# A change to a kernel

A Trainium2 kernel in raw Bass for eight cores. Each change is traced through the code before it is run; then its result is given, and at the end why.

## The inputs

From the reference program:

~~~python
kernel_name = 'mk_adaln_d1_jaxref_1024_45a2c3'
~~~

The reference program's inputs, by name, type and shape, before any split over the cores:

~~~text
L0_attn_X: float32 [8, 2048, 1024]
L0_attn_Wq: float32 [1024, 1024]
L0_attn_Wk: float32 [1024, 1024]
L0_attn_Wv: float32 [1024, 1024]
L0_attn_W_G: float32 [1024, 1024]
L0_attn_W_O: float32 [1024, 1024]
L0_ffn_W1: float32 [1024, 4096]
L0_ffn_b1: float32 [4096]
L0_ffn_quantum_phases: float32 [4096]
L0_ffn_quantum_weights_real: float32 [4096]
L0_ffn_quantum_weights_imag: float32 [4096]
L0_ffn_W2: float32 [4096, 1024]
L0_ffn_b2: float32 [1024]
L0_c: float32 [8, 1024]
L0_wmod: float32 [1024, 6144]
~~~

## The kernel

This version passes the check below. Parts that the changes do not touch are left out, as marked.

~~~python
import numpy as np
import ml_dtypes
from contextlib import ExitStack
import concourse.bass as bass
import concourse.mybir as mybir
from concourse.bass_utils import run_bass_kernel_spmd
F32 = mybir.dt.float32
BF16 = mybir.dt.bfloat16
AF = mybir.ActivationFunctionType
ALU = mybir.AluOpType
AX = mybir.AxisListType
S, D, H, DH = 2048, 1024, 8, 128
# ... lines 13 to 20 left out
def host_constants():
    cst = {}
    cst["id_bf"] = np.eye(128, dtype=np.float32).astype(ml_dtypes.bfloat16)
# ... lines 24 to 37 left out
N_X = len(STREAM)
STREAM += [("x2", i) for i in range(16)]
ITEM = {key: i for i, key in enumerate(STREAM)}
MODSEG = {"sa": 0, "ca": 1, "ga": 2, "sb": 3, "cb": 4, "gb": 5}
COLUMN = {key: i for i, key in enumerate([(nm, k) for nm in ("ga", "sb", "cb", "gb") for k in range(8)])}
def stream_table():
    slot, nth, behind = [], [], {}
    count, last = [0] * 8, [None] * 8
    for i in range(len(STREAM)):
        s = i % 8 if i < N_EARLY else (i - N_EARLY) % 4 if i < N_X + 8 else (i - N_X) % 2
        slot.append(s)
        nth.append(count[s])
        if last[s] is not None:
            behind[i] = last[s]
        count[s] += 1
        last[s] = i
    return slot, nth, behind
def row_slot_table():
    place = {}
    for k in range(8):
        place[("ga", k)] = k
        place[("wo", k)] = k if k < 4 else k + 4
    for nm in ("sb", "cb"):
        for k in range(8):
            place[(nm, k)] = (0, 1, 8, 9)[k % 4]
    for k in range(8):
        place[("gb", k)] = (2, 3, 0, 1, 0, 1, 8, 9)[k]
    table, count = {}, [0] * 12
    for key, slot in place.items():
        table[key] = (slot, count[slot])
        count[slot] += 1
    return table
WO_DVE, WO_POOL = (4, 5, 0, 2, 6), (1, 3, 7)
# ... lines 71 to 77 stand in the diff
    order = [("hT", 0, dk) for dk in range(8)] + [("vg", 0, j) for j in range(16)]
# ... lines 79 to 100 stand in the diff
    wide = order.index(("wo", 3, 7)) + 1
    for t in range(NT):
        if t > 0:
            order += [("w1", t, fk) for fk in range(32)]
        if t == 0:
            order += [("w2", 0, m) for m in range(8)]
        else:
            for m in range(8):
                order.append(("w2", t, m))
    table, count = {}, [0] * 8
    for i, key in enumerate(order):
        b = i % 8 if i < first else (i - first) % 3 if i < wide else (i - wide + 3) % 8
        table[key] = (b, count[b])
        count[b] += 1
    return table, order
def build_program():
    nc = bass.Bass("TRN2", target_bir_lowering=False)
    X_h = nc.dram_tensor("L0_attn_X", [S, D], F32, kind="ExternalInput").ap()
    Wq_h = nc.dram_tensor("Wq_by_head", [D, D], F32, kind="ExternalInput").ap()
    Wk_h = nc.dram_tensor("Wk_by_head", [D, D], F32, kind="ExternalInput").ap()
    Wv_h = nc.dram_tensor("L0_attn_Wv", [D, D], F32, kind="ExternalInput").ap()
    Wg_h = nc.dram_tensor("L0_attn_W_G", [D, D], F32, kind="ExternalInput").ap()
    Wo_h = nc.dram_tensor("L0_attn_W_O", [D, D], F32, kind="ExternalInput").ap()
    W1_h = nc.dram_tensor("L0_ffn_W1", [D, DFF], F32, kind="ExternalInput").ap()
    W2_h = nc.dram_tensor("L0_ffn_W2", [DFF, D], F32, kind="ExternalInput").ap()
    vec_h = nc.dram_tensor("vecs", [128, 128], F32, kind="ExternalInput").ap()
    b2_h = nc.dram_tensor("L0_ffn_b2", [1, D], F32, kind="ExternalInput").ap()
    c_h = nc.dram_tensor("c_row", [1, D], F32, kind="ExternalInput").ap()
    wmT_h = nc.dram_tensor("wmod_T", [6 * D, D], F32, kind="ExternalInput").ap()
    cst_h = {}
    for name, arr in host_constants().items():
        dt = BF16 if arr.dtype == ml_dtypes.bfloat16 else F32
        cst_h[name] = nc.dram_tensor(name, list(arr.shape), dt, kind="ExternalInput").ap()
# ... lines 134 to 143 left out
    wo = at("wo", 65536, [128, 8, 1024], BF16)
    v_sb = at("v_sb", 81920, [128, 4, 1024], BF16)
    g_sb = at("g_sb", 90112, [128, 4, 1024], BF16)
    gT = [at(f"gT{i}", 98304 + 8192 * i, [128, 8, 512], BF16) for i in range(2)]
# ... lines 148 to 152 left out
    A = 131072
# ... lines 154 to 163 left out
    gated = [at(f"gated{i}", A + 27648 + 1024 * i, [128, 4, 128], BF16) for i in range(3)]
# ... lines 165 to 186 left out
    C = 208896
    id_bf = at("id_bf_sb", C, [128, 128], BF16)
# ... lines 189 to 220 left out
    banks, order = bank_table()
    with ExitStack() as ctx:
        def sem(name):
            return ctx.enter_context(nc.semaphore(name))
        psum = [ctx.enter_context(nc.psum_tensor(f"pb{i}", [128, 512], F32)) for i in range(8)]
# ... lines 226 to 255 left out
        s_v = sem("s_dve_chain")
        s_full = [sem(f"s_bank{i}_full") for i in range(8)]
        s_free = [sem(f"s_bank{i}_copied") for i in range(8)]
        s_qarg = sem("s_quantum_args")
        s_qsin = sem("s_quantum_sines")
        s_silu = sem("s_silu_done")
        s_lnv = sem("s_ln_var_ready")
        s_lns = sem("s_ln_std_ready")
        s_qdone = sem("s_quantum_done")
        s_bcol = sem("s_second_mod_columns")
        s_wg = [sem(f"s_wg{k}_loaded") for k in range(8)]
        s_wqk = [sem(f"s_wqk_head{h}_loaded") for h in range(8)]
        s_w1 = [sem(f"s_w1q{q}_loaded") for q in range(4)]
        s_w2 = [sem(f"s_w2q{q}_loaded") for q in range(4)]
        s_sc = sem("s_scores_mm")
        s_ktp = sem("s_kT_mm")
        s_mask = sem("s_scores_masked")
        s_ktm = sem("s_kT_copied")
        s_kv = sem("s_kv_mm")
        s_m3 = sem("s_m123_ready")
        s_m4 = sem("s_m4_ready")
        s_mb = sem("s_mb_cast")
        s_mp = sem("s_mp_cast")
        s_av = sem("s_av_mm")
        s_gsq = sem("s_gn_squares")
        s_gstd = sem("s_gn_std")
        s_gated = sem("s_gated_ready")
        s_xl = [sem(f"s_xres{i}_loaded") for i in range(3)]
        s_st = [sem(f"s_xres{i}_stored") for i in range(3)]
        s_l2v = sem("s_ln2_var_ready")
        s_l2s = sem("s_ln2_std_ready")
        s_sin = sem("s_sin_ready")
# ... lines 288 to 293 stand in the diff
            eng.wait_ge(s_full[b], u + 1)
        def wait_copied(eng, key):
            b, u = banks[key]
            eng.wait_ge(s_free[b], u + 1)
        def bank(key):
            return psum[banks[key][0]]
        def sem_full(key):
            return s_full[banks[key][0]]
        def sem_copied(key):
            return s_free[banks[key][0]]
        with nc.Block("blk") as blk:
            @blk.sync
            def _(sync):
                def issue(key):
                    kind, k = key
                    i = ITEM[key]
                    dst = slots[slot_of[i]]
                    if kind in MODSEG:
                        src = wmT_h[MODSEG[kind] * 1024 + k * 128:MODSEG[kind] * 1024 + (k + 1) * 128, :]
                    elif kind == "x":
                        src = X_h[k * 128:(k + 1) * 128, :]
                    else:
                        for e in (2 * k, 2 * k + 1):
                            sync.wait_ge(s_st[e % 3], 16 * (e // 3 + 1))
                        src = x2_h[k * 128:(k + 1) * 128, :]
                    if i in behind:
                        sync.wait_ge(s_cons, behind[i] + 1)
                    sync.dma_start(dst[:, :], src).then_inc(s_ld[slot_of[i]], 16)
                def res_load(n):
                    e = n % 32
                    rows, cs = slice((e // 2) * 128, (e // 2 + 1) * 128), slice((e % 2) * 512, (e % 2 + 1) * 512)
                    if n >= 32:
                        sync.wait_ge(s_st[e % 3], 16 * (e // 3 + 1))
                        src = x2_h[rows, cs]
                    else:
                        src = X_h[rows, cs]
                    sync.dma_start(xres[n % 3][:, :], src).then_inc(s_xl[n % 3], 16)
                def res_store(n):
                    e = n % 32
                    rows, cs = slice((e // 2) * 128, (e // 2 + 1) * 128), slice((e % 2) * 512, (e % 2 + 1) * 512)
                    if n < 32:
                        wait_copied(sync, ("wo", e // 8, e % 8))
                        dst = x2_h[rows, cs]
                    else:
                        sync.wait_ge(s_outr, e + 1)
                        dst = out_h[rows, cs]
                    sync.dma_start(dst, xres[n % 3][:, :]).then_inc(s_st[n % 3], 16)
                    if 3 <= n + 2 < 64:
                        sync.wait_ge(s_st[(n - 1) % 3], 16 * ((n - 1) // 3 + 1))
                        res_load(n + 2)
                def transposed(tt):
                    for c in range(4):
                        last = ("x", 4 * tt + c) if tt < 4 else ("x2", 4 * (tt - 4) + c)
# ... lines 347 to 352 stand in the diff
                    first_x(c)
                for key in STREAM[:N_EARLY]:
                    issue(key)
                for k in range(8):
                    if k == 4:
                        sync.wait_ge(s_x0n, 4)
                    sync.dma_start(wvf[k][:, :], Wv_h[k * 128:(k + 1) * 128, :]).then_inc(s_wvf[k], 16)
                for c in range(4):
                    issue(("x", 4 + c))
# ... lines 362 to 369 stand in the diff
                transposed(2)
# ... lines 371 to 389 stand in the diff
                            issue(("x2", 4 * t + 4 + c))
                    for m in range(8):
                        if t < 3 and m == 0:
                            wait_full(sync, ("w1", t, 31))
                            transposed(5 + t)
                        res_store(32 + 8 * t + m)
                for i in range(3):
                    sync.wait_ge(s_st[i], 16 * len(range(i, 64, 3)))
            @blk.gpsimd
            def _(gpsimd):
                def head_weights(h):
                    for dst, src in ((wq, Wq_h), (wk, Wk_h)):
                        gpsimd.dma_start(dst[:, h, :, :], src[h * 128:(h + 1) * 128, :]
                                         ).then_inc(s_wqk[h], 16)
                def centre_right(k):
                    gpsimd.wait_ge(s_vm, k + 1)
                    gpsimd.tensor_tensor(wv[:, k, 512:1024].rearrange("p (h d) -> p h d", h=4),
                                         wvf[k][:, 512:1024].rearrange("p (h d) -> p h d", h=4),
                                         vmean[:, k, 4:8].unsqueeze(2).to_broadcast([128, 4, 128]),
                                         ALU.add).then_inc(s_wvp, 1)
                def row_load(nm, k):
                    slot, _ = row_of[(nm, k)]
                    if nm in MODSEG:
                        src = wmT_h[MODSEG[nm] * 1024 + k * 128:MODSEG[nm] * 1024 + (k + 1) * 128, :]
                    else:
                        src = Wo_h[k * 128:(k + 1) * 128, :]
                    gpsimd.dma_start(rows[slot][:, :], src).then_inc(s_lr[slot], 16)
                def summed(nm, k):
                    gpsimd.wait_ge(s_col, COLUMN[(nm, k)] + 1)
                def wo_scale_pool(k):
                    slot, nth = row_of[("wo", k)]
                    gpsimd.wait_ge(s_lr[slot], 16 * (nth + 1))
                    gpsimd.tensor_tensor(wo[:, k, :], rows[slot][:, :], ga[:, :], ALU.mult).then_inc(s_wop, 1)
# ... lines 423 to 453 left out
                for k in (4, 5):
                    row_load("wo", k)
                wait_full(gpsimd, ("k", 7))
                for k in (6, 7):
                    row_load("wo", k)
                for k in range(4):
                    summed("ga", k)
                    row_load("wo", k)
# ... lines 462 to 482 left out
                wait_full(gpsimd, ("wo", 1, 7))
# ... lines 484 to 511 left out
                gpsimd.wait_ge(s_gated, 32)
                w2_quarter(0)
                wait_full(gpsimd, ("wo", 3, 7))
# ... lines 515 to 517 left out
            def _(tensor):
                pos = [0]
                def take(key):
                    assert order[pos[0]] == key, (order[pos[0]], key)
                    pos[0] += 1
                    b, u = banks[key]
                    if u > 0:
                        tensor.wait_ge(s_free[b], u)
                    return psum[b]
                def transposes_h(tt, dk):
                    p = take(("hT", tt, dk))
                    if dk == 0:
                        tensor.wait_ge(s_cons, ITEM[("x", 4 * tt + 3)] + 1)
                    for c in range(4):
                        mm = tensor.matmul(p[:, c * 128:(c + 1) * 128], hpre[:, c, dk * 128:(dk + 1) * 128],
                                           id_bf[:, :], start=True, stop=True)
                    mm.then_inc(sem_full(("hT", tt, dk)), 1)
                def first_transposes():
                    p = [take(("hT", 0, dk)) for dk in range(8)]
                    for c in range(4):
                        tensor.wait_ge(s_x0n, c + 1)
                        for dk in range(8):
                            mm = tensor.matmul(p[dk][:, c * 128:(c + 1) * 128],
                                               hpre[:, c, dk * 128:(dk + 1) * 128],
                                               id_bf[:, :], start=True, stop=True)
                            if c == 3:
                                mm.then_inc(sem_full(("hT", 0, dk)), 1)
                def first_vg(w):
                    js = range(8) if w == "g" else range(8, 16)
                    p = {}
                    for dk in range(8):
# ... lines 549 to 558 left out
                        for j in js:
                            _, half, c = vg_kind(0, j)
                            if dk == 0:
                                p[j] = take(("vg", 0, j))
                            mm = tensor.matmul(p[j][:, :], hT0[:, dk, c * 128:(c + 1) * 128],
                                               wt[:, dk, half * 512:(half + 1) * 512],
                                               start=(dk == 0), stop=(dk == 7))
                            if dk == 7:
                                mm.then_inc(sem_full(("vg", 0, j)), 1)
# ... lines 568 to 575 left out
                def vg(t, j):
                    w, half, c = vg_kind(t, j)
                    p = take(("vg", t, j))
                    wt = wv if w == "v" else wg
                    for dk in range(8):
# ... lines 581 to 585 left out
                        mm = tensor.matmul(p[:, :], hT_of(t)[:, dk, c * 128:(c + 1) * 128],
                                           wt[:, dk, half * 512:(half + 1) * 512],
                                           start=(dk == 0), stop=(dk == 7))
                    mm.then_inc(sem_full(("vg", t, j)), 1)
                def proj(name, wt, n):
                    t, h = n // 8, n % 8
                    p = take((name, n))
                    if t == 0:
                        tensor.wait_ge(s_wqk[h], 32)
                    for dk in range(8):
                        mm = tensor.matmul(p[:, :], wt[:, h, dk, :], hT_of(t)[:, dk, :],
                                           start=(dk == 0), stop=(dk == 7))
                    mm.then_inc(sem_full((name, n)), 1)
                def skt(n):
# ... lines 600 to 609 left out
                    for c in range(4):
                        mm = tensor.matmul(psum[3][:, c * 128:(c + 1) * 128], k[:, c, :], q[:, c, :],
                                           start=True, stop=True)
                    mm.then_inc(s_sc, 1)
                    if n > 0:
                        tensor.wait_ge(s_ktm, n)
                    for c in range(4):
                        mm = tensor.matmul(psum[4][:, c * 128:(c + 1) * 128], k[:, c, :], id_bf[:, :],
                                           start=True, stop=True)
                    mm.then_inc(s_ktp, 1)
                def kv(n):
                    h = n % 8
                    tensor.wait_ge(s_ktm, n + 1)
                    if n == 0:
                        for j in range(8, 16):
                            wait_copied(tensor, ("vg", 0, j))
                    if n > 0:
                        if n <= 24:
                            tensor.wait_ge(s_m4, n)
                        else:
                            tensor.wait_ge(s_m3, n)
                    for c in range(4 if n < 24 else 3):
                        mm = tensor.matmul(psum[5][:, c * 128:(c + 1) * 128], ktm[n % 2][:, c, :],
                                           v_sb[:, c, h * 128:(h + 1) * 128], start=True, stop=True)
                    mm.then_inc(s_kv, 1)
                def av(n):
                    t, h = n // 8, n % 8
                    p = psum[6 + n % 2]
                    tensor.wait_ge(s_mask, n + 1)
                    tensor.wait_ge(s_mb, n + 1)
                    if t > 0:
                        tensor.wait_ge(s_mp, n - 7)
                    if n >= 2:
                        tensor.wait_ge(s_gated, n - 1)
                    for c in range(4):
                        out = p[:, c * 128:(c + 1) * 128]
                        cross = t > 0 or c > 0
                        mm = tensor.matmul(out, abuf[n % 2][:, c, :], v_sb[:, c, h * 128:(h + 1) * 128],
                                           start=True, stop=not cross)
                        if cross:
# ... lines 650 to 668 stand in the diff
                    for h in range(8):
                        mm = tensor.matmul(p[:, :], gT[t % 2][:, h, c * 128:(c + 1) * 128],
                                           wo[:, h, half * 512:(half + 1) * 512],
                                           start=(h == 0), stop=(h == 7))
                    mm.then_inc(sem_full(("wo", t, g)), 1)
                def tail(t, j):
                    n0 = 8 * t
                    if j == 0:
# ... lines 677 to 691 stand in the diff
                        mm = tensor.matmul(p[:, :], act[:, fk, c * 128:(c + 1) * 128],
                                           w2[fk // 8][:, fk % 8, half * 512:(half + 1) * 512],
                                           start=(first and fk == fks[0]), stop=(last and fk == fks[-1]))
                    return mm
                tensor.wait_ge(s_crow, 16)
                tensor.wait_ge(s_ones, 1)
                for half in range(2):
                    tensor.matmul(psum[6 + half][:, :], ones[0:1, :], c_row[:, half * 512:(half + 1) * 512],
                                  start=True, stop=True).then_inc(s_crm, 1)
                tensor.wait_ge(s_id, 16)
                tensor.wait_ge(s_silu, 2)
                first_transposes()
                first_vg("g")
                first_vg("v")
                for t in range(NT):
                    for j in range(16 if t > 0 else 0):
                        tail(t - 1, j)
                        if t == 1 and j == 11:
                            gate_rows(0)
                        vg(t, j)
                    for s in range(8):
                        n = 8 * t + s
                        proj("q", wq, n)
                        if s >= 2:
# ... lines 716 to 723 stand in the diff
                        if t > 0:
                            out_proj(t - 1, s)
                        for dk in HT_STEP[s] if t == 0 else []:
                            transposes_h(1, dk)
                for t in range(NT):
                    for fk in range(32):
                        if t == 0:
                            tail(3, fk)
                            if fk % 8 == 0:
                                tensor.wait_ge(s_w1[fk // 8], 128)
                            if fk == 9:
                                gate_rows(1)
                        p = take(("w1", t, fk))
                        q, f = fk // 8, fk % 8
                        for dk in range(8):
                            if fk == 0:
                                tensor.wait_ge(s_h2, 8 * (t + 2) + dk + 1)
                            mm = tensor.matmul(p[:, :], w1[q][:, dk, f * 128:(f + 1) * 128], hT0[:, dk, :],
                                               start=(dk == 0), stop=(dk == 7))
                        mm.then_inc(sem_full(("w1", t, fk)), 1)
                        if t == 0 and 10 <= fk < 18:
                            out_proj(3, fk - 10)
                            if fk == 17:
                                tensor.wait_ge(s_mask, 32)
                                tensor.wait_ge(s_ktm, 32)
                                tensor.wait_ge(s_m3, 32)
                                tensor.wait_ge(s_gated, 32)
                                tensor.wait_ge(s_rowc, 4)
                    if t == 0:
                        down = [take(("w2", 0, m)) for m in range(8)]
                        for q in (1, 0):
                            tensor.wait_ge(s_w2[q], 128)
# ... lines 756 to 758 left out
                        for m in range(8):
                            for q in (2, 3):
# ... lines 761 to 763 left out
                                mm = w2_part(down[m], m, range(8 * q, 8 * q + 8), False, q == 3)
                            mm.then_inc(sem_full(("w2", 0, m)), 1)
                    else:
                        for m in range(8):
                            p = take(("w2", t, m))
                            for q in range(4):
                                if m == 0:
                                    tensor.wait_ge(s_act, 32 * t + 8 * q + 8)
                                mm = w2_part(p, m, range(8 * q, 8 * q + 8), q == 0, q == 3)
                            mm.then_inc(sem_full(("w2", t, m)), 1)
                assert pos[0] == len(order)
            @blk.scalar
            def _(scalar):
                def hT_copy(tt, dk):
                    key = ("hT", tt, dk)
                    wait_full(scalar, key)
                    scalar.activation(hT_of(tt)[:, dk, :], bank(key)[:, :], AF.Identity,
                                      bias=sa_c[:, dk:dk + 1], scale=ca_c[:, dk:dk + 1]
                                      ).then_inc(sem_copied(key), 1)
                def modulate(tt, dk):
                    sc, bi = (ca_c, sa_c) if tt < 4 else (cb_c, sb_c)
                    if dk == 0:
                        for c in range(4):
                            scalar.wait_ge(s_tr[c], 16 * (tt - 1))
                        if tt == 4:
                            scalar.wait_ge(s_bcol, 1)
                    scalar.activation(hT_of(tt)[:, dk, :], hT_of(tt)[:, dk, :], AF.Identity,
                                      bias=bi[:, dk:dk + 1], scale=sc[:, dk:dk + 1]).then_inc(s_h2, 1)
                def first_modulate(dk):
                    scalar.wait_ge(s_ca1, dk + 1)
                    scalar.wait_ge(s_cons, ITEM[("sa", dk)] + 1)
                    wait_copied(scalar, ("hT", 0, dk))
                    scalar.activation(hT0[:, dk, :], hT0[:, dk, :], AF.Identity,
                                      bias=sa_c[:, dk:dk + 1], scale=ca_c[:, dk:dk + 1]).then_inc(s_h0, 1)
                def centre_left(k):
                    scalar.wait_ge(s_vm, k + 1)
                    for h in range(4):
                        op = scalar.activation(wv[:, k, h * 128:(h + 1) * 128], wvf[k][:, h * 128:(h + 1) * 128],
                                               AF.Identity, bias=vmean[:, k, h:h + 1])
                    op.then_inc(s_wva, 1)
                def gate_copy(i, dst):
                    for half in range(2):
                        scalar.wait_ge(s_rowf, 2 * i + half + 1)
                        scalar.activation(dst[:, half * 512:(half + 1) * 512], psum[3 + half][:, :], AF.Copy
                                          ).then_inc(s_rowc, 1)
                def vg_copy(t, j):
                    w, half, c = vg_kind(t, j)
                    key = ("vg", t, j)
                    wait_full(scalar, key)
                    dst = v_sb if w == "v" else g_sb
                    scalar.activation(dst[:, c, half * 512:(half + 1) * 512], bank(key)[:, :],
                                      AF.Copy if w == "v" else AF.Silu).then_inc(sem_copied(key), 1)
                def k_copy(n):
                    key = ("k", n)
                    wait_full(scalar, key)
                    scalar.activation(kring[n % 2][:, :, :], bank(key)[:, :], AF.Copy
                                      ).then_inc(sem_copied(key), 1)
                def ktm_copy(n):
                    scalar.wait_ge(s_ktp, n + 1)
                    scalar.activation(ktm[n % 2][:, :, :], psum[4][:, :], AF.Copy,
                                      scale=cols[:, n % 8:n % 8 + 1]).then_inc(s_ktm, 1)
                def squares(n):
                    p = psum[6 + n % 2]
                    scalar.wait_ge(s_av, n + 1)
                    for c in range(4):
                        op = scalar.activation(junk[:, c, :], p[:, c * 128:(c + 1) * 128], AF.Square,
                                               accum_out=ss[:, n % 2, c:c + 1])
                    op.then_inc(s_gsq, 1)
                    scalar.wait_ge(s_gsq, n + 1)
                    scalar.activation(gstd[:, n % 2, :], ss[:, n % 2, :], AF.Sqrt,
                                      bias=cols[:, 9 + n % 8:10 + n % 8], scale=1.0 / 128.0
                                      ).then_inc(s_gstd, 1)
                def m4_cast(n):
                    h = n % 8
                    scalar.wait_ge(s_m4, n + 1)
                    scalar.activation(mp[:, h, :], mst[:, h, :], AF.Copy, scale=GAMMA_C[h]
                                      ).then_inc(s_mp, 1)
                def m_cast(n):
# ... lines 842 to 852 stand in the diff
                                      ).then_inc(s_lns, 1)
                def ln2_std(t):
                    scalar.wait_ge(s_l2v, 4 * (t + 1))
                    scalar.activation(std2[:, 4 * t:4 * t + 4], mv2[:, 4 * t:4 * t + 4, 1], AF.Sqrt,
                                      bias=cols[:, 8:9]).then_inc(s_l2s, 1)
                def tail_before(t, j):
                    n0 = 8 * t
                    if j == 0:
                        ktm_copy(n0 + 7)
                        squares(n0 + 6)
                        if t < 3:
# ... lines 864 to 880 stand in the diff
                scalar.dma_start(c_row[:, :], c_h).then_inc(s_crow, 16)
                scalar.dma_start(cols[:, :], cst_h["cols"]).then_inc(s_cols, 16)
                scalar.dma_start(id_bf[:, :], cst_h["id_bf"]).then_inc(s_id, 16)
                scalar.dma_start(vecs[:, :], vec_h).then_inc(s_vecs, 16)
                scalar.dma_start(keep[:, :], cst_h["keep"]).then_inc(s_keep, 16)
                for half in range(2):
                    scalar.wait_ge(s_crm, half + 1)
                    scalar.activation(silu_r[:, half * 512:(half + 1) * 512], psum[6 + half][:, :], AF.Silu
                                      ).then_inc(s_silu, 1)
                scalar.wait_ge(s_cols, 16)
                for c in range(4):
                    scalar.wait_ge(s_x0v, c + 1)
                    scalar.activation(stdA[:, c:c + 1], mvA[:, c, 1:2], AF.Sqrt, bias=cols[:, 8:9]
                                      ).then_inc(s_x0s, 1)
                for dk in range(8):
                    wait_full(scalar, ("hT", 0, dk))
                    scalar.activation(hT0[:, dk, :], bank(("hT", 0, dk))[:, :], AF.Copy
                                      ).then_inc(sem_copied(("hT", 0, dk)), 1)
                for dk in range(8):
                    first_modulate(dk)
                    if dk == 2:
                        scalar.wait_ge(s_qarg, 1)
                        scalar.activation(quant[:, 4, 0:64], quant[:, 2, 0:64], AF.Sin).then_inc(s_qsin, 1)
                        scalar.activation(dummy[:, 0:1], cols[:, 0:1], AF.Silu)
                for j in range(8):
                    vg_copy(0, j)
                for k in range(3, 8):
                    centre_left(k)
                for t in range(NT):
                    for j in range(16) if t > 0 else range(12, 16):
                        if t > 0:
                            tail_before(t - 1, j)
                        if t == 1 and j == 11:
                            gate_copy(0, ga)
                        vg_copy(t, j)
                        if t > 0:
                            tail_behind(t - 1, j)
                        if t == 1 and j == 14:
                            ln_std(2)
                        if t == 2 and j == 9:
                            ln_std(3)
                    for s in range(8):
                        n = 8 * t + s
                        if s >= 1:
                            ktm_copy(n - 1)
                        if s >= 2:
# ... lines 927 to 934 stand in the diff
                        if t == 0 and s == 2:
                            ln_std(1)
                        if t == 0:
                            for dk in HT_STEP[s]:
                                hT_copy(1, dk)
                        else:
                            for dk in MOD_STEP[s]:
                                modulate(t + 1, dk)
                for t in range(NT):
                    for fk in range(32):
                        key, n = ("w1", t, fk), 32 * t + fk
                        if t == 0:
                            tail_before(3, fk)
                        if t == 0 and fk == 9:
                            gate_copy(1, gb)
                        wait_full(scalar, key)
                        if n >= 2:
                            wait_copied(scalar, ("w1", (n - 2) // 32, (n - 2) % 32))
                        scalar.activation(u_b[n % 2][:, :], bank(key)[:, :], AF.Sin,
                                          bias=be_c[:, fk:fk + 1], scale=0.1).then_inc(s_sin, 1)
                        if t == 0:
                            tail_behind(3, fk)
                    if t == 0:
                        ln2_std(3)
                    if t < 3:
                        for dk in range(8):
                            modulate(5 + t, dk)
            @blk.vector
            def _(vector):
                chained = [0]
                def after(inst):
                    chained[0] += 1
# ... lines 967 to 1057 left out
                def clamp_column(nm, col, dg):
# ... lines 1059 to 1063 left out
                    vector.tensor_mul(dg[:, :, :], id_bf[:, :].unsqueeze(1).to_broadcast([128, 8, 128]),
                                      col[:, :].unsqueeze(2).to_broadcast([128, 8, 128])).then_inc(s_diag, 1)
                def wo_scale(k):
                    x = row_loaded("wo", k)
                    vector.tensor_mul(wo[:, k, :], x[:, :], ga[:, :]).then_inc(s_wod, 1)
# ... lines 1069 to 1080 left out
                def first_v_copy(j):
# ... lines 1082 to 1084 left out
                    vector.tensor_copy(v_sb[:, c, half * 512:(half + 1) * 512], bank(key)[:, :]
                                       ).then_inc(sem_copied(key), 1)
                def q_copy(n):
                    key = ("q", n)
                    wait_full(vector, key)
                    vector.tensor_copy(qring[n % 3][:, :, :],
                                       bank(key)[:, :].rearrange("p (c d) -> p c d", c=4)
                                       ).then_inc(sem_copied(key), 1)
                def mask(n):
                    h = n % 8
                    vector.wait_ge(s_sc, n + 1)
                    vector.tensor_mul(abuf[n % 2][:, :, :],
                                      psum[3][:, :].rearrange("p (c d) -> p c d", c=4),
                                      maskg[:, h, :].unsqueeze(1).to_broadcast([128, 4, 128])
                                      ).then_inc(s_mask, 1)
                def states(n):
                    t, h = n // 8, n % 8
                    ch = chain[n % 2]
                    vector.wait_ge(s_kv, n + 1)
                    if n >= 2:
                        vector.wait_ge(s_mb, n - 1)
                    if t > 0:
                        vector.wait_ge(s_mp, n - 7)
                    for c in range(4 if t < 3 else 3):
                        dst = ch[:, c, :] if c < 3 else mst[:, h, :]
                        kv = psum[5][:, c * 128:(c + 1) * 128]
                        if t == 0 and c == 0:
                            op = vector.tensor_copy(dst, kv)
                        else:
                            src = mst[:, h, :] if c == 0 else ch[:, c - 1, :]
                            op = vector.scalar_tensor_tensor(dst, src, GAMMA_C[h], kv, ALU.mult, ALU.add)
                        if c < 2:
                            after(op)
                        elif c == 2:
                            op.then_inc(s_m3, 1)
                            if t < 3:
                                vector.wait_ge(s_m3, n + 1)
                        else:
                            op.then_inc(s_m4, 1)
                def gate(n):
                    h = n % 8
# ... lines 1126 to 1132 stand in the diff
                                                         grs[:, n % 2, c:c + 1],
                                                         g_sb[:, c, h * 128:(h + 1) * 128],
                                                         ALU.mult, ALU.mult)
                    op.then_inc(s_gated, 1)
                def residual(t, g):
                    key, n = ("wo", t, g), 8 * t + g
                    xr = xres[n % 3]
                    wait_full(vector, key)
                    vector.wait_ge(s_xl[n % 3], 16 * (n // 3 + 1))
                    vector.tensor_add(xr[:, :], bank(key)[:, :], xr[:, :]).then_inc(sem_copied(key), 1)
                    wait_copied(vector, key)
                    op = vector.bn_stats(st6w[:, g % 2, :], xr[:, :])
                    if g % 2 == 1:
                        after(op)
                        vector.bn_aggr(mv2[:, 4 * t + g // 2, :], st6w[:, :, :]).then_inc(s_l2v, 1)
                def tail(t, j):
                    n0 = 8 * t
                    if j == 0:
                        mask(n0 + 7)
                        gate(n0 + 6)
                        if t >= 1:
                            ln2_reciprocal(t - 1)
                    elif j == 1:
                        states(n0 + 7)
                    elif j == 3:
                        gate(n0 + 7)
                def from_stream(t):
                    return lambda c: loaded(("x", 4 * t + c))
                def in_slots(t):
                    return lambda c: slots[slot_of[ITEM[("x", 4 * t + c)]]]
                first_stats(0)
                for c in range(1, 4):
# ... lines 1165 to 1235 left out
                for t in range(NT):
                    if t == 2:
                        ln2_reciprocal(3)
                    for fk in range(32):
# ... lines 1240 to 1246 left out
                        vector.scalar_tensor_tensor(tb[:, :], u_b[n % 2][:, :], ap_c[:, fk:fk + 1],
                                                    bank(key)[:, :], ALU.mult, ALU.add
                                                    ).then_inc(sem_copied(key), 1)
# ... lines 1250 to 1264 left out
                    for m in range(8):
# ... lines 1266 to 1271 left out
                        vector.tensor_mul(tb[:, :], bank(key)[:, :], gb[:, cs]).then_inc(sem_copied(key), 1)
# ... lines 1273 to 1278 left out
def kernel(**inputs):
# ... lines 1280 to 1303 left out
    for b in range(8):
# ... lines 1305 to 1308 left out
        in_maps.append(m)
    res = run_bass_kernel_spmd(nc, in_maps, core_ids=list(range(8)))
    return np.stack([np.asarray(r["OUT"]) for r in res.results], axis=0)
~~~

## The check

Each version is built for the chip and then run in the instruction-level simulator with its race detector on. The run must end, and the outputs must be finite and agree with the reference within bounds. A version can fail by a data race, a semaphore race, a deadlock, NaN or inf, wrong values, a read of memory that it has not written, or a refusal by the build. The simulator fills memory that was never written with NaN and refuses most reads of bytes that still belong to an earlier tile.

## Change 1, to the kernel above

~~~diff
--- before.py
+++ after.py
@@ -71,7 +71,6 @@
 def vg_kind(t, j):
     first, second = ("g", "v") if t == 0 else ("v", "g")
     return (first if j < 8 else second), (j % 8) // 4, j % 4
-TAIL_GT = {1: 4, 3: 5, 5: 6, 9: 7}
 HT_STEP = [[], [], [], [], [], [0, 1], [2, 3, 4], [5, 6, 7]]
 MOD_STEP = [[], [], [0], [1], [2, 3], [4], [5, 6], [7]]
 def bank_table():
@@ -79,22 +78,16 @@
     first = len(order)
     for t in range(NT):
         for j in range(16 if t > 0 else 0):
-            if j in TAIL_GT:
-                order.append(("gT", 8 * (t - 1) + TAIL_GT[j]))
             order.append(("vg", t, j))
         for s in range(8):
             n = 8 * t + s
             order.append(("q", n))
-            if s >= 4:
-                order.append(("gT", n - 4))
             order.append(("k", n))
             if t > 0:
                 order.append(("wo", t - 1, s))
             if t == 0:
                 order += [("hT", 1, dk) for dk in HT_STEP[s]]
     for fk in range(32):
-        if fk in TAIL_GT:
-            order.append(("gT", 24 + TAIL_GT[fk]))
         order.append(("w1", 0, fk))
         if 10 <= fk < 18:
             order.append(("wo", 3, fk - 10))
@@ -288,6 +281,7 @@
         s_act = sem("s_act_ready")
         s_outr = sem("s_out_ready")
         s_tr = [sem(f"s_hpre{c}_transposed") for c in range(4)]
+        s_gtr = [sem(f"s_gated{i}_transposed") for i in range(3)]
         s_h2 = sem("s_h_modulated_in_place")
         def wait_full(eng, key):
             b, u = banks[key]
@@ -347,6 +341,13 @@
                         sync.wait_ge(s_cons, ITEM[last] + 1)
                         sync.dma_start_transpose(hT_of(tt)[:, :, c * 128:(c + 1) * 128], hpre[:, c, :]
                                                  ).then_inc(s_tr[c], 16)
+                def gated_transposed(n):
+                    sync.wait_ge(s_gated, n + 1)
+                    if n % 8 == 0 and n >= 16:
+                        wait_full(sync, ("wo", n // 8 - 2, 7))
+                    sync.dma_start_transpose(
+                        gT[(n // 8) % 2][:, n % 8, :].rearrange("p (c d) -> p c d", c=4),
+                        gated[n % 3][:, :, :].rearrange("p c d -> p (c d)")).then_inc(s_gtr[n % 3], 16)
                 def first_x(c):
                     sync.dma_start(x0[c][:, :], X_h[c * 128:(c + 1) * 128, :]).then_inc(s_x0[c], 16)
                 for c in range(4):
@@ -362,8 +363,12 @@
                 sync.wait_ge(s_qdone, 1)
                 for n in range(3):
                     res_load(n)
+                for n in range(2):
+                    gated_transposed(n)
                 for c in range(4):
                     issue(("x", 8 + c))
+                for n in range(2, 8):
+                    gated_transposed(n)
                 wait_full(sync, ("k", 7))
                 sync.wait_ge(s_wod, len(WO_DVE))
                 sync.wait_ge(s_wop, len(WO_POOL))
@@ -371,19 +376,33 @@
                 for c in range(4):
                     issue(("x", 12 + c))
                 for g in range(8):
+                    if g >= 2:
+                        gated_transposed(6 + g)
                     res_store(g)
+                for n in (14, 15):
+                    gated_transposed(n)
                 wait_full(sync, ("k", 15))
                 transposed(3)
                 for i in range(4):
                     issue(("x2", i))
                 for g in range(8):
+                    if g >= 2:
+                        gated_transposed(14 + g)
                     res_store(8 + g)
+                for n in (22, 23):
+                    gated_transposed(n)
                 wait_full(sync, ("k", 23))
                 transposed(4)
                 for i in range(4, 8):
                     issue(("x2", i))
-                for g in range(16):
+                for g in range(8):
+                    if g >= 2:
+                        gated_transposed(22 + g)
                     res_store(16 + g)
+                for n in (30, 31):
+                    gated_transposed(n)
+                for g in range(8):
+                    res_store(24 + g)
                 for t in range(NT):
                     if 1 <= t < 3:
                         for c in range(4):
@@ -650,19 +669,12 @@
                             st = mp[:, h, :] if c == 0 else mb[:, c - 1, :]
                             mm = tensor.matmul(out, qring[n % 3][:, c, :], st, start=False, stop=True)
                     mm.then_inc(s_av, 1)
-                def gated_T(n):
-                    p = take(("gT", n))
-                    tensor.wait_ge(s_gated, n + 1)
-                    for c in range(4):
-                        mm = tensor.matmul(p[:, c * 128:(c + 1) * 128], gated[n % 3][:, c, :], id_bf[:, :],
-                                           start=True, stop=True)
-                    mm.then_inc(sem_full(("gT", n)), 1)
                 def out_proj(t, g):
                     c, half = g // 2, g % 2
                     p = take(("wo", t, g))
                     if g == 0:
-                        for h in range(8):
-                            wait_copied(tensor, ("gT", 8 * t + h))
+                        for i in range(3):
+                            tensor.wait_ge(s_gtr[i], 16 * len(range(i, 8 * t + 8, 3)))
                         if t == 0:
                             tensor.wait_ge(s_wod, len(WO_DVE))
                             tensor.wait_ge(s_wop, len(WO_POOL))
@@ -677,15 +689,9 @@
                         av(n0 + 6)
                         skt(n0 + 7)
                     elif j == 1:
-                        gated_T(n0 + 4)
                         kv(n0 + 7)
                     elif j == 3:
                         av(n0 + 7)
-                        gated_T(n0 + 5)
-                    elif j == 5:
-                        gated_T(n0 + 6)
-                    elif j == 9:
-                        gated_T(n0 + 7)
                 def w2_part(p, m, fks, first, last):
                     c, half = m // 2, m % 2
                     for fk in fks:
@@ -716,8 +722,6 @@
                             av(n - 2)
                         if s >= 1:
                             skt(n - 1)
-                        if s >= 4:
-                            gated_T(n - 4)
                         proj("k", wk, n)
                         if s >= 1:
                             kv(n - 1)
@@ -842,11 +846,6 @@
                     scalar.wait_ge(s_m3, n + 1)
                     scalar.activation(mb[:, :, :], chain[n % 2][:, :, :], AF.Copy,
                                       scale=GAMMA_C[n % 8]).then_inc(s_mb, 1)
-                def gT_copy(n):
-                    key = ("gT", n)
-                    wait_full(scalar, key)
-                    scalar.activation(gT[(n // 8) % 2][:, n % 8, :], bank(key)[:, :], AF.Copy
-                                      ).then_inc(sem_copied(key), 1)
                 def ln_std(b):
                     scalar.wait_ge(s_lnv, b)
                     scalar.activation(stdA[:, :], mvA[:, :, 1], AF.Sqrt, bias=cols[:, 8:9]
@@ -864,17 +863,10 @@
                             m4_cast(n0 + 6)
                         if t >= 1:
                             ln2_std(t - 1)
-                    elif j == 1:
-                        gT_copy(n0 + 4)
                     elif j == 3:
                         squares(n0 + 7)
                         if t < 3:
                             m4_cast(n0 + 7)
-                        gT_copy(n0 + 5)
-                    elif j == 5:
-                        gT_copy(n0 + 6)
-                    elif j == 9:
-                        gT_copy(n0 + 7)
                 def tail_behind(t, j):
                     if j == 1:
                         m_cast(8 * t + 7)
@@ -927,8 +919,6 @@
                             squares(n - 2)
                             if t < 3:
                                 m4_cast(n - 2)
-                        if s >= 4:
-                            gT_copy(n - 4)
                         k_copy(n)
                         if s >= 1:
                             m_cast(n - 1)
@@ -1126,7 +1116,7 @@
                     vector.wait_ge(s_gstd, n + 1)
                     after(vector.reciprocal(grs[:, n % 2, :], gstd[:, n % 2, :]))
                     if n >= 3:
-                        wait_full(vector, ("gT", n - 3))
+                        vector.wait_ge(s_gtr[n % 3], 16 * (n // 3))
                     for c in range(4):
                         op = vector.scalar_tensor_tensor(gated[n % 3][:, c, :],
                                                          psum[6 + n % 2][:, c * 128:(c + 1) * 128],
~~~

### Trace

1. Hunks, in diff order.
 - `TAIL_GT` removed, and all `("gT", n)` keys leave `bank_table`, so the `(i - first) % 3` dealing of banks 0-2 shifts.
 - New `s_gtr`, three DMA semaphores.
 - New `gated_transposed(n)` on the sync queue: reads `gated[n % 3]`, writes `gT[(n // 8) % 2][:, n % 8, :]`, adds 16 to `s_gtr[n % 3]`.
 - Its calls: n=0,1 before `issue(("x", 8 + c))`, 2..7 before `transposed(2)`, then 8..31 woven into the `res_store` loops; the last `range(16)` loop is split in two.
 - Tensor: `gated_T` and its calls removed; `out_proj` g==0 waits on `s_gtr`.
 - Scalar: `gT_copy` and its calls at tail j=1,3,5,9 and s>=4 removed.
 - Vector: `gate` waits on `s_gtr[n % 3]` in place of `wait_full(("gT", n - 3))`.

2. Transpose shape and legality. The source is [128, 512] bf16, the destination view [128, 4, 128]. The existing `transposed` goes from [128, 1024] to [128, 8, 128] block by block, so here gT[p, c, d] = gated[d, c, p]. That equals the four identity matmuls followed by a copy. The Trainium skill's DMA page asks for HWDGE, a 2-byte dtype, an SBUF destination, a partition count that is a multiple of 16 and 32-byte alignment. All hold: sync, BF16, gT at 98304 with 1024-byte rows per head, gated at steps of 1024. The same page warns of corruption between two transposing streams; both transpose users in the printed code issue from sync, which is one stream.

3. Can two transposes on one `s_gtr` be in flight together? Transpose n waits `s_gated >= n + 1`. `gate(n)` waits `s_gtr[n % 3] >= 16 * (n // 3)`. For n=3: 16, transpose 0 done. For n=17: 16*5=80, transposes 2,5,8,11,14 done. For n=31: 160, ten transposes 1..28 done. So n+3 on the same semaphore starts only after n has landed, and the full count is unambiguous. The reuse of `gated[n % 3]` is closed by that same wait.

4. `out_proj` waits. t=0: ranges up to 8 give 3, 3, 2, so 48, 48, 32, covering n=0..7. t=3: 11, 11, 10, so 176, 176, 160, covering n=0..31. Reuse of gT: n=16 waits full `("wo", 0, 7)` and n=24 waits full `("wo", 1, 7)`. Later n of that group follow on the same queue, after the wait. This closes.

5. Does the sync queue block itself? n=0,1 need gates at t=0 s=2,3. Then x 8..11 need x 4..7 consumed, which PE already requires at s=5 (`transposes_h(1, 0)`). `gate(5)` needs transpose 2, but `av(5)` comes at s=7, past that point. n=6,7 need gates at tail j=0 and 3, before `gate_rows(0)` at j=11 and the Wo scaling. In the store loop, transpose 8 sits before `res_store(2)`, whose `res_load(4)` serves `residual(0, 4)` at s=4; `gate(8)` depends on `av(8)`, issued at s=2. `gate(14)` needs transpose 11, placed after `res_store(4)`, done by then. Transposes 30,31 need tail(3, 0) and tail(3, 3), ahead of `out_proj(3, 0)` at fk=10. No printed line gives a cycle; the vector main loop is left out.

6. Banks. PE takes keys in `order`, with matching removals on both sides, so the assertion holds. The ring still looks three keys back, and with gT gone the third key back is never later in the program than before. Keys 0..23 and the eight-bank part after `wide` keep their rules. Each `s_free[b]` increment remains serialised by `take`. This closes.

7. Removed waits on scalar. `gT_copy(n0 + 7)` at tail j=9 ran `wait_full(scalar, ("gT", n0 + 7))`. PE filled that bank only after `tensor.wait_ge(s_gated, n + 1)`. So scalar, from j=9 on, was ordered behind `gate(n0 + 7)` on vector. Question: does something scalar writes later rely on that?

8. `vg_copy(t, j)` writes `g_sb[:, c, half * 512:(half + 1) * 512]` for j=8..15 when t>0, since `vg_kind` gives ("v", "g"). j=12..15 have half=1, columns 512..1023, heads 4..7. `gate(n)` reads `g_sb[:, c, h * 128:(h + 1) * 128]`; for n0+7 that is columns 896..1023. So `vg_copy(t, 12)` must follow `gate(n0 + 7)` of the previous group, a write after a read across two engines.

9. Which waits remain for t=3, n0=16, `gate(23)` against `vg_copy(3, 12)`?
 - Scalar's own at j=0..12: `ktm_copy(23)` on `s_ktp`, `squares` on `s_av` and `s_gsq`, `m4_cast` on `s_m4`, `m_cast` on `s_m3`, `ln2_std(1)` on `s_l2v`, and `wait_full` per vg.
 - `squares(23)` precedes `gate(23)`, since the gate waits `s_gstd >= 24`.
 - `m4_cast(23)` needs `states(23)`, which vector issues in its tail at j=1, after `gate(22)` but before `gate(23)` at j=3. That orders head 6, not head 7.
 - `ln2_std(1)` waits for residual statistics of group 1, made earlier.
 - `ln_std` calls in this loop occur only at t=1 j=14 and t=2 j=9; `gate_copy(0, ga)` only at t=1.

10. Does PE carry the order through `s_full`? `av(23)` at j=3 waits `s_gated >= 22`, gates 0..21 only. `take(("vg", 3, 12))` waits for the bank of `("vg", 3, 9)`, freed by scalar itself. The tail has no other work after j=3. Five lines inside `vg` are left out, at the place where hT readiness for each dk must be waited; nothing printed puts a gate wait there. The `s_gtr` values reach only vector and PE's `out_proj(2, 0)`, at s=0 after all of the vg loop. Sync's later `transposed(4)` reaches scalar through `s_tr` only in the step loop, also after vg. So nothing printed orders `gate(23)`'s read before the scalar write of `g_sb[:, 0, 512:1024]`.

11. Other groups. For t=1, `gate_rows(0)` at j=11 may order through vector's diagonal, and for t=2 `ln_std(3)` at j=9 may; those vector positions are left out. For t=3 neither exists. In heads 0..3, j=8..11 is covered by `av(n0 + 7)`'s `s_gated` wait. The v_sb writes are covered: half 1 starts at j=4, after `av(n0 + 7)` on PE.

12. Other uses of the lost order: `abuf` is covered by `s_sc`, `qring` by PE order before the q bank fills, `mb` and `mp` by `squares`. Early tenants of gT's bytes are in left-out lines and stay undecided.

13. Forecast: the new transposes, their semaphores and the queue order hold. The fault met is a read and a write of `g_sb` head-7 columns with no order, `gate(23)` on vector against `vg_copy(3, 12)` on scalar. In time the gate probably runs long before, so values would come out right and no hang is expected; the race detector should report it, because the only chain went through the removed `gT_copy`. The remaining chance of passing lies in the left-out lines of `vg`.

Verdict before the run: it fails with a data race (chance of passing: 10 in 100).

### Result

The version failed with a data race.

~~~text
RaceCondition: Single-core race (core 0)
WRITE(g_sb_53) without proper synchronization with prior op READ(g_sb_53) which is DVE instruction #470, but this WRITE is only synchronized with DVE instructions through #468.
Prior Instruction I-7859 : DVE TensorScalarPtr out=[dt.bfloat16@gated2_84_set:[[512, 128], [1, 128]]] in=[dt.float32@pb7_set:[[512, 128], [1, 128]], dt.float32@grs_152_set+4:[[8, 128], [1, 1]], dt.bfloat16@g_sb_53_set+896:[[4096, 128], [1, 128]]] op0=AluOpType.mult reverse0=False op1=AluOpType.mult reverse1=False apply_transpose=False is_tensor_scalar_addr=False is_scalar_tensor_tensor=True is_tensor_tensor_scan=False negate_second_output=False 
Current Instruction I-6377 : ACT Activation out=[dt.bfloat16@g_sb_53_set+512:[[4096, 128], [1, 512]]] in=[dt.float32@pb2_set:[[512, 128], [1, 512]], 0, 1, 0] func=ActivationFunctionType.Silu  update:S[s_bank2_copied]++1
~~~

## Trying a fix

Steps 8 to 10 found it: the message's read of `g_sb` at +896 with `pb7` and `gated2` is `gate(23)` at c=0, and the ACT Silu write at +512 is `vg_copy(3, 12)`. Removing `gT_copy(n0 + 7)` at j=9 cut the chain; scalar must again wait for `s_gated` there.

~~~diff
--- before.py
+++ after.py
@@ -868,4 +868,6 @@
                         if t < 3:
                             m4_cast(n0 + 7)
+                    elif j == 9:
+                        scalar.wait_ge(s_gated, n0 + 8)
                 def tail_behind(t, j):
                     if j == 1:
~~~

At j=9 of group t+1, `s_gated >= n0 + 8` counts `gate(n0 + 7)`, so the writes from `vg_copy(t + 1, 12)` on follow its reads. The same line restores the order before `gate_copy(1, gb)` at fk=9. No deadlock is expected: the gate needs `squares(n0 + 7)` from j=3 and a transpose placed earlier on sync. The remaining risk is a later race in left-out feed-forward lines or in bytes shared with `gated`, now read by a DMA. Chance of passing: 84 in 100.

The patched version passed the check.

The pass confirms that a scalar wait at j=9 orders the `g_sb` rewrite behind the gate; the patched version was not run on a chip. It cures the fault and keeps the DMA transposes. It gives up overlap of `vg_copy(t, 9)` to `vg_copy(t, 11)` with the gate. "must again wait for `s_gated` there" is too strict: directly before `vg_copy(t, 12)` would do. Need for the fk=9 wait is not proven.

## Why change 1 failed

A rewrite has to wait for another engine's last read. The Trainium skill's architecture overview says that engines run in parallel and that unsynchronised access to the same memory is a hazard, so a chip could read new gate values if vector lags. Two waits protected these lines before: `gated_T(n0 + 7)` on PE, through the later bank fills, and `gT_copy(n0 + 7)` on scalar.

The trace in hindsight. The forecast was right. Steps 8 to 10 decided it: the column overlap, the list of remaining waits on scalar, and PE's `s_gated >= 22`.

Step 13 is false in "the only chain went through the removed `gT_copy`". PE's removed `gated_T(n0 + 7)` stood before `vg(t, 9)` and waited `s_gated >= n + 1`, so the fills of `("vg", t, 9)` onward carried the order to `vg_copy` as well. The try's "cut the chain" also names one of two.

The result settles step 10's doubt about the lines left out of `vg`: they hold no gate wait that orders this pair. Step 11's t=1 and t=2 cases rested on left-out vector lines; the wait at j=9 covers both. Step 12's early tenants of gT were undecided; the patched version's pass shows no race there in the simulator.

To carry over. When a copy or transpose is moved to another queue, list what each deleted wait also ordered on its engine: here, the removed gT waits on PE and scalar were what kept the next `g_sb` writes behind the last gate's reads.
